# A change to a kernel

A Trainium2 kernel in raw Bass. Each change is traced through the code before it is run; then its result is given, and at the end why.

## The inputs

From the reference program:

~~~python
kernel_name = 'mk_flamingo_gated_d4_seqx_r8_b5ca84'
~~~

The reference program's inputs, by name, type and shape:

~~~text
x: float32 [4, 256, 256]
ctx_1024: float32 [4, 256, 128]
fside_BxSx2_0: float32 [4, 256, 2]
g_xattn: float32 [4]
g_ffn: float32 [4]
L0_xattn_in_proj_w: float32 [256, 128]
L0_xattn_conv_w: float32 [256, 1, 4]
L0_xattn_conv_b: float32 [256]
L0_xattn_x_proj_w: float32 [40, 256]
L0_xattn_dt_proj_w: float32 [256, 8]
L0_xattn_dt_proj_b: float32 [256]
L0_xattn_A_log: float32 [256, 16]
L0_xattn_D: float32 [256]
L0_ffn_gate_weight: float32 [16, 256]
L0_ffn_expert_bias: float32 [16]
L0_ffn_gate_proj: float32 [16, 128, 256]
L0_ffn_up_proj: float32 [16, 128, 256]
L0_ffn_down_proj: float32 [16, 256, 128]
L0_ffn_shared_gate: float32 [128, 256]
L0_ffn_shared_up: float32 [128, 256]
L0_ffn_shared_down: float32 [256, 128]
L1_xattn_in_proj_w: float32 [256, 128]
L1_xattn_conv_w: float32 [256, 4]
L1_xattn_conv_b: float32 [256]
L1_xattn_x_proj_w: float32 [40, 256]
L1_xattn_dt_proj_w: float32 [256, 8]
L1_xattn_dt_proj_b: float32 [256]
L1_xattn_A_log: float32 [256, 16]
L1_xattn_D: float32 [256]
L1_ffn_w_gate_up: float32 [2048, 256]
L1_ffn_w_proj: float32 [256, 1024]
L2_xattn_Wq: float32 [256, 256]
L2_xattn_Wkv: float32 [128, 512]
L2_xattn_Wout: float32 [256, 256]
L2_xattn_bout: float32 [256]
L2_ffn_gate_w: float32 [256, 768]
L2_ffn_up_w: float32 [256, 768]
L2_ffn_down_w: float32 [768, 256]
L2_ffn_gate_scale: float32 [768]
L2_ffn_up_scale: float32 [768]
L2_ffn_down_scale: float32 [256]
L3_xattn_Wq: float32 [128, 128]
L3_xattn_bq: float32 [128]
L3_xattn_Wk: float32 [128, 128]
L3_xattn_bk: float32 [128]
L3_ffn_gate_w: float32 [16, 256]
L3_ffn_w1: float32 [16, 176, 256]
L3_ffn_w2: float32 [16, 256, 176]
L3_ffn_w3: float32 [16, 176, 256]
L3_ffn_sw1: float32 [352, 256]
L3_ffn_sw2: float32 [256, 352]
L3_ffn_sw3: float32 [352, 256]
~~~

## The kernel

This version passes the check below. Parts that the changes do not touch are left out, as marked.

~~~python
from contextlib import ExitStack
import numpy as np
import concourse.bass as bass
from concourse import mybir
ALU = mybir.AluOpType
ACT = mybir.ActivationFunctionType
F32 = mybir.dt.float32
BF16 = mybir.dt.bfloat16
I32 = mybir.dt.int32
AX = mybir.AxisListType
P = 128
BATCH = 4
SEQ = 256
TOK = BATCH * SEQ
NT = TOK // P
DIM = 256
DC = DIM // P
CTX = 128
HALF = TOK // 2
# ... lines 20 to 24 left out
NEXP = 16
HEADS = 32
HD = 8
# ... lines 28 to 31 left out
TWO_PI = 2 * np.pi
# ... lines 33 to 39 left out
for _f in FFN:
    _f["cols"] = _f["units"] * _f["width"]
# ... lines 42 to 49 stand in the diff
for _c, _w in COLS:
    COL_AT[_c] = (_n, _w)
# ... lines 52 to 59 left out
def flamingo(nc, a, out, stop_after):
    with ExitStack() as ctx:
# ... lines 62 to 65 left out
        X = sb("X", [P, NT, DIM])
        Z = sb("Z", [P, NT, DIM])
        ZT = sb("ZT", [P, DC, TOK])
        ctxT = sb("ctxT", [P, TOK])
        cols = sb("cols", [P, NCOLS])
        ident = sb("ident", [P, P])
# ... lines 72 to 76 left out
        WGU = 12672
        W = sb("W", [P, WGU + 6400])
        M = sb("M", [P, 19656])
        N = sb("N", [P, 4096])
        ps = ctx.enter_context(nc.psum_tensor("ps", [P, 8, 512], F32))
        dbl_dram = [nc.dram_tensor(f"dbl_scratch{l}", (2 * NSTATE, TOK), F32, kind="Internal").ap() for l in (0, 1)]
        def col(name):
            at, w = COL_AT[name]
            return cols[:, at:at + w]
        class Region:
            def __init__(self, tensor):
                self.tensor, self.at = tensor, 0
            def take(self, n):
                self.at += n
                assert self.at <= self.tensor.shape[1], self.at
                return self.tensor[:, self.at - n:self.at]
# ... lines 93 to 133 left out
        gscale = m.take(96)
        gscale_b = m.take(48).bitcast(BF16)
# ... lines 136 to 158 stand in the diff
        f8s = m.take(1536 + DIM)
        m = Region(M)
        q3 = m.take(TOK)
        k3 = m.take(TOK)
        e3 = m.take(BATCH * 2 * SEQ).rearrange("p (b q k) -> p b q k", b=BATCH, q=2)
        att3T = m.take(BATCH * 2 * SEQ).rearrange("p (b k q) -> p b k q", b=BATCH, k=2)
# ... lines 165 to 167 left out
        def S(name):
            if name not in sems:
                sems[name] = sem(name)
            return sems[name]
        names = ["ld_x", "ld_ctx", "ld_cols", "ld_mw", "ld_w0", "tanh_done", "dve_chain", "pool_chain", "act_chain",
                 "ln_mv", "ln_rstd", "z_done", "zt_tr", "zt_done",
                 "inproj", "xpad_done", "conv_done", "u_done", "xdbl_ps", "xdbl_done", "dbl_out", "dtps", "sp_in", "sp_abs",
                 "sp_exp", "sp_ln", "delta_done", "du_done", "a_done", "dA_rdy", "dBu_rdy", "h_rdy", "hC_rdy", "y_acc",
                 "taps", "acur", "silu2_done", "dA1_rdy", "dBu1_rdy", "h1_rdy", "hC1_rdy", "y1_acc", "sz_done", "yg_done", "y_tr", "xm_done", "out_done", "bc0", "bc1", "fin",
# ... lines 177 to 183 stand in the diff
            S(n)
        block = ctx.enter_context(nc.Block())
        def ln_vector(dve, link, k):
            for t in range(NT):
                nc.vector.bn_stats(stats[:, t, :], X[:, t, :]).then_inc(S("dve_chain"), 1)
# ... lines 189 to 193 left out
            for t in range(NT):
                nc.vector.tensor_scalar(Z[:, t, :], X[:, t, :], mv[:, t, 0:1], rstd[:, t:t + 1],
                                        ALU.subtract, ALU.mult).then_inc(S("z_done"), 1)
        def ln_gpsimd(pool, link, k):
            pool.wait_ge(S("ln_mv"), NT * (k + 1))
            link(nc.gpsimd.tensor_scalar(vpe[:], mv[:, :, 1], LN_EPS, None, ALU.add))
            nc.gpsimd.tensor_tensor(rstd[:], vpe[:], col("mhalf"), ALU.pow).then_inc(S("ln_rstd"), 1)
# ... lines 201 to 210 left out
        def ln_scalar(act, k, kt):
            for half in range(2):
                for c in range(DC):
                    act.wait_ge(S("zt_tr"), 4 * kt + 2 * half + c + 1)
                    nc.scalar.activation(ZT[:, c, half * HALF:(half + 1) * HALF], ps[:, 4 + 2 * half + c, :],
                                         ACT.Copy).then_inc(S("zt_done"), 1)
# ... lines 217 to 219 left out
        def load_rows(sp, l, n, par):
            for dst, row in ((Bb, n[0]), (Cb, n[1])) if isinstance(n, tuple) else ((Bb, n), (Cb, n + NSTATE)):
                src = dbl_dram[l][row, :] if isinstance(row, int) else dbl_dram[l][bass.ds(row, 1), :]
                src = src.rearrange("(o n) -> o n", o=1) if isinstance(row, int) else src
                sp.dma_start(dst[:, par, :], src.to_broadcast([P, TOK])).then_inc(S(f"bc{par}"), 16)
# ... lines 225 to 421 left out
            def steps(i, first):
                for par in range(2):
                    pool.wait_ge(S(f"bc{par}"), 32 + i * 32)
                    for t in range(2):
                        if not (first and par == 0):
                            pool.wait_ge(S("h_rdy"), i * 4 + 2 * par + t - 1)
                        nc.gpsimd.tensor_tensor(dBu[:, t, :], du[0][:, t, :], Bb[:, par, :],
                                                ALU.mult).then_inc(S("dBu_rdy"), 1)
# ... lines 430 to 434 left out
            def steps(i, first):
                for par in range(2):
                    for t in range(2):
                        g = i * 4 + 2 * par + t
                        dve.wait_ge(S("dA_rdy"), g + 1)
                        dve.wait_ge(S("dBu_rdy"), g + 1)
                        if not (first and par == 0):
                            dve.wait_ge(S("hC_rdy"), g - 1)
                        nc.vector.tensor_tensor_scan(hst[:, t, :], dA[:, t, :], dBu[:, t, :], 0.0,
                                                     ALU.mult, ALU.add).then_inc(S("h_rdy"), 1)
                    dve.wait_ge(S(f"bc{par}"), 32 + i * 32)
                    for t in range(2):
                        g = i * 4 + 2 * par + t
                        dve.wait_ge(S("h_rdy"), g + 1)
                        if not (first and par == 0):
                            dve.wait_ge(S("y_acc"), g - 1)
                        nc.vector.tensor_tensor(hC[:, t, :], hst[:, t, :], Cb[:, par, :],
                                                ALU.mult).then_inc(S("hC_rdy"), 1)
# ... lines 453 to 566 left out
                nc.gpsimd.tensor_tensor(inv[:, par:par + 1], sumsq[:, par:par + 1], col("rms_eps"), ALU.add).then_inc(S("pool_chain"), 1)
                pool.wait_ge(S("pool_chain"), at + 1)
                nc.gpsimd.tensor_tensor(inv[:, par:par + 1], inv[:, par:par + 1], col("mhalf")[:, 0:1],
                                        ALU.pow).then_inc(S("pool_chain"), 1)
# ... lines 571 to 600 left out
            def body(i, par, first):
                t = i * 2 + par
                pe.wait_ge(S("ztt_rdy"), zbase + (t + 1) * per_tile)
                for s in range(nu):
                    if not (first and s < 2):
                        pe.wait_ge(S("h_done"), UNIT_BASE[f] + t * nu + s - 1)
                    for c in range(DC):
                        last = nc.tensor.matmul(ps[:, UBANK[(par * nu + s) % 2], 0:2 * w],
                                                ztt[:, par, c, :], gu[:, c, s, :], start=(c == 0), stop=(c == DC - 1))
                    last.then_inc(S("up_done"), 1)
                    if s < 3 and not first:
                        turn_down(t - 1, 1 - par, nu + s)
                    turn_down(t, par, s)
            def tail(t):
                for s in range(3):
                    turn_down(t, 1, nu + s)
# ... lines 617 to 621 left out
            def evacuate(t, par, s):
                if f == 1 and s == nu + 1:
                    act.wait_ge(S("h_done"), UNIT_BASE[f] + (t + 1) * nu)
                    if not (isinstance(t, int) and t < 2):
                        act.wait_ge(S("inv_done"), t - 1)
                    nc.scalar.activation(square, hidden(f, par)[:, 0:spec["cols"]], ACT.Square, scale=spec["cols"] ** -0.5,
                                         accum_out=sumsq[:, par:par + 1]).then_inc(S("sq_done"), 1)
                for c in slots[s][1]:
                    k = min(P, spec["cols"] - c * P)
                    act.wait_ge(S("tr_done"), CHUNK_BASE[f] + t * nch + c + 1)
                    nc.scalar.activation(hT[0:k, c % 4, :], ps[0:k, TBANK[(par * nch + c) % 2], 0:P],
                                         ACT.Copy).then_inc(S("hT_done"), 1)
            def body(i, par, first):
                t = i * 2 + par
                if f == 0:
                    mamba1_columns(act, t)
                for s in range(nu):
                    act.wait_ge(S("up_done"), UNIT_BASE[f] + t * nu + s + 1)
                    func, scale = (ACT.Tanh, 0.5) if f == 0 else (ACT.Silu, 1.0)
                    nc.scalar.activation(sg[:, (par * nu + s) % 2, 0:w], ps[:, UBANK[(par * nu + s) % 2], 0:w],
                                         func, scale=scale).then_inc(S("silu_done"), 1)
                    if s < 3 and not first:
                        evacuate(t - 1, 1 - par, nu + s)
                    evacuate(t, par, s)
                    if f == 0 and s < 16 and s % 4 < 2:
                        mamba1_scalar(act, t, s)
            def tail(t):
                for s in range(3):
                    evacuate(t, 1, nu + s)
# ... lines 651 to 663 left out
            def body(i, par, first):
                t = i * 2 + par
                for s in range(nu):
                    dve.wait_ge(S("silu_done"), UNIT_BASE[f] + t * nu + s + 1)
                    slot = (par * nu + s) % 2
                    hv = hidden(f, par)[:, s * w:(s + 1) * w]
                    if f == 0:
                        nc.vector.scalar_tensor_tensor(sg[:, slot, 0:w], sg[:, slot, 0:w], 1.0, ps[:, UBANK[slot], 0:w],
                                                       ALU.add, ALU.mult).then_inc(S("silu2_done"), 1)
                        dve.wait_ge(S("silu2_done"), t * nu + s + 1)
                    if f in (0, 3):
                        nc.vector.scalar_tensor_tensor(hv, sg[:, slot, 0:w], cwt[:, par, s:s + 1],
                                                       ps[:, UBANK[slot], w:2 * w], ALU.mult,
                                                       ALU.mult).then_inc(S("h_done"), 1)
                    else:
                        nc.vector.tensor_tensor(hv, sg[:, slot, 0:w], ps[:, UBANK[slot], w:2 * w],
                                                ALU.mult).then_inc(S("h_done"), 1)
                    if s == 2 and not first:
                        update(t - 1, 1 - par)
                    if f == 0 and s:
                        mamba1_vector(dve, t, s - 1)
# ... lines 685 to 723 left out
        def router_vector(dve, link, r):
# ... lines 725 to 759 left out
            else:
# ... lines 761 to 764 left out
                mx = sm[:, 0:NT].rearrange("p (t o) -> p t o", o=1).to_broadcast([P, NT, NEXP])
# ... lines 766 to 769 left out
                rc = sm[:, 2 * NT:3 * NT].rearrange("p (t o) -> p t o", o=1).to_broadcast([P, NT, NEXP])
# ... lines 771 to 773 left out
        def ternary_vector(dve, link):
# ... lines 775 to 787 left out
            nc.vector.tensor_tensor(tq2, wb, tq1, ALU.add).then_inc(S("wq_done"), 1)
        psb = ps[:].rearrange("p b n -> p (b n)").bitcast(BF16).rearrange("p (b n) -> p b n", b=8)
        def ternary_tensor(pe):
            pe.wait_ge(S("wq_done"), 1)
            for bank in range(6):
                for k in range(8):
                    if bank < 4:
                        at = ((bank % 2) * 8 + k) * DIM + (bank // 2) * P
                    else:
                        at = 4096 + (bank - 4) * 1024 + k * P
                    last = nc.tensor.transpose(psb[:, bank, k * P:(k + 1) * P], tq2[:, at:at + P], identb)
                last.then_inc(S("wq_tr"), 1)
        def ternary_scalar(act):
            _, gu, dn = ffn_views(1)
            for bank in range(6):
                act.wait_ge(S("wq_tr"), bank + 1)
                dst = gu[:, bank // 2, :, (bank % 2) * P:(bank % 2 + 1) * P] if bank < 4 else \
                    dn[:, 0:8, (bank - 4) * P:(bank - 3) * P]
                nc.scalar.activation(dst, psb[:, bank, :].rearrange("p (k n) -> p k n", k=8), ACT.Copy).then_inc(S("w1_rdy"), 1)
        def fp8_vector(dve, link):
            dve.wait_ge(S("ld_f2"), 64)
            for at, n, sat, in ((0, 3072, 0), (WGU, 1536, 1536)):
# ... lines 810 to 813 left out
                link(nc.vector.tensor_tensor(w, w, c, ALU.add))
                link(nc.vector.tensor_tensor(w, w, c, ALU.subtract))
                if at == 0:
                    w4 = w.rearrange("p (c n) -> p c n", c=DC)
                    sc_ = f8s[:, 0:1536].rearrange("p (o n) -> p o n", o=1).to_broadcast([P, DC, 1536])
                else:
# ... lines 820 to 825 stand in the diff
            lo = TWO_PI - hi
            magic = 1.5 * 2.0 ** 23
# ... lines 828 to 834 stand in the diff
                link(nc.vector.scalar_tensor_tensor(dst, turns, -lo, dst, ALU.mult, ALU.add))
# ... lines 836 to 854 stand in the diff
                nc.scalar.activation(dst, dst, ACT.Sin).then_inc(S("trig"), 1)
            act.wait_ge(S("ld_a2"), 128)
            for g in range(4):
# ... lines 858 to 863 stand in the diff
                for t in range(2):
# ... lines 865 to 868 left out
            for c in range(2):
                for x, w in enumerate((wk2, wks2)):
                    for half in range(2):
                        last = nc.tensor.matmul(ps[:, 4 * c + 2 * x + half, :], w[:, c * P:(c + 1) * P],
                                                ctxT[:, half * HALF:(half + 1) * HALF], start=True, stop=True)
# ... lines 874 to 880 stand in the diff
                            last = nc.tensor.matmul(ps[:, 4 * c + 2 * x + half, :], w[:, z, c * P:(c + 1) * P],
# ... lines 882 to 997 stand in the diff
            att2 = att.rearrange("p t h n -> p t (h n)")
# ... lines 999 to 1004 left out
            for g in range(4):
                pe.wait_ge(S("att_T"), 2 * (g // 2) + 2)
                for t in range(2):
                    for c in range(DC):
                        last = nc.tensor.matmul(ps[:, 4 + g, t * DIM:(t + 1) * DIM],
                                                ZT[:, c, (2 * g + t) * P:(2 * g + t + 1) * P], wo2[:, c, :],
# ... lines 1011 to 1017 stand in the diff
                    nc.scalar.activation(ZT[:, c, half * HALF:(half + 1) * HALF], ps[:, 2 * half + c, :],
                                         ACT.Copy).then_inc(S("att_T"), 1)
        def attn2_out_vector(dve, link):
# ... lines 1021 to 1027 stand in the diff
                nc.vector.scalar_tensor_tensor(xv, tmp, tanh_g[:, 2:3], xv, ALU.mult, ALU.add).then_inc(S("a2_done"), 1)
                dve.wait_ge(S("a2_done"), g + 1)
        def attn3_tensor(pe):
            pe.wait_ge(S("ld_a3"), 32)
            for x, w in enumerate((wq3, wk3)):
# ... lines 1033 to 1061 left out
        def attn3_scalar(act):
            for x, (dst, bias) in enumerate(((q3, "bq3"), (k3, "bk3"))):
                act.wait_ge(S("qk3"), x + 1)
                nc.scalar.activation(dst, ps[:, 2 * x:2 * x + 2, :].rearrange("p a n -> p (a n)"), ACT.Identity,
                                     bias=col(bias)).then_inc(S("qk3_rdy"), 1)
            for b in range(BATCH):
                act.wait_ge(S("mx3"), b + 1)
                for q in range(2):
                    nc.scalar.activation(e3[:, b, q, :], ps[:, 4 + b, q * SEQ:(q + 1) * SEQ], ACT.Exp,
                                         bias=nm3[:, 2 * b + q:2 * b + q + 1],
# ... lines 1072 to 1075 left out
        def attn3_vector(dve, link):
            for b in range(BATCH):
                dve.wait_ge(S("s3"), b + 1)
                nc.vector.tensor_reduce(nm3[:, 2 * b:2 * b + 2], ps[:, 4 + b, :].rearrange("p (q k) -> p q k", q=2), AX.X,
                                        ALU.max, negate=True).then_inc(S("mx3"), 1)
            for b in range(BATCH):
                dve.wait_ge(S("e3_done"), 2 * b + 2)
                link(nc.vector.reciprocal(rcp3[:, 2 * b:2 * b + 2], sum3[:, 2 * b:2 * b + 2]))
                rc = rcp3[:, 2 * b:2 * b + 2].rearrange("p (q o) -> p q o", o=1).to_broadcast([P, 2, SEQ])
                nc.vector.tensor_tensor(e3[:, b], e3[:, b], rc, ALU.mult).then_inc(S("n3"), 1)
        def attn3_out_vector(dve):
            for b in range(BATCH):
                dve.wait_ge(S("y3"), b + 1)
                xv = X[:, 2 * b:2 * b + 2, :].rearrange("p a n -> p (a n)")
                nc.vector.scalar_tensor_tensor(xv, ps[:, 4 + b, :], tanh_g[:, 3:4], xv, ALU.mult,
                                               ALU.add).then_inc(S("a3_done"), 1)
            dve.wait_ge(S("a3_done"), 4)
        class Link:
            def __init__(self, eng, s):
                self.eng, self.s, self.count = eng, s, 0
            def __call__(self, ins):
                self.count += 1
                ins.then_inc(self.s, 1)
                self.eng.wait_ge(self.s, self.count)
        @block.sync
        def _(sp):
# ... lines 1102 to 1108 left out
            sp.dma_start(ident[:], a["ident"]).then_inc(S("ld_cols"), 16)
            sp.dma_start(X[:], a["x"]).then_inc(S("ld_x"), 16)
# ... lines 1111 to 1117 left out
            _, gu, dn = ffn_views(0)
            sp.dma_start(gu, a["gu0"]).then_inc(S("ld_w0"), 16)
            sp.dma_start(dn, a["dn0"]).then_inc(S("ld_w0"), 16)
            mamba1_sync(sp)
# ... lines 1122 to 1135 stand in the diff
            sp.dma_start(wq3, a["wq3"]).then_inc(S("ld_a3"), 16)
            sp.dma_start(wk3, a["wk3"]).then_inc(S("ld_a3"), 16)
            _, gu, dn = ffn_views(3)
            sp.dma_start(gu, a["gu3"]).then_inc(S("ld_w3"), 16)
            sp.dma_start(dn, a["dn3"]).then_inc(S("ld_w3"), 16)
            sp.wait_ge(S("x_done"), 4 * NT)
            sp.dma_start(out, X[:]).then_inc(S("out_done"), 16)
            sp.wait_ge(S("out_done"), 16)
        @block.scalar
        def _(act):
            act.wait_ge(S("ld_cols"), 32)
            nc.scalar.activation(tanh_g[:], col("tg"), ACT.Tanh).then_inc(S("tanh_done"), 1)
# ... lines 1148 to 1150 left out
            act.wait_ge(S("y_tr"), BATCH)
# ... lines 1152 to 1173 left out
        def _(pool):
# ... lines 1175 to 1192 left out
        def _(pe):
# ... lines 1194 to 1205 left out
            pe.wait_ge(S("xm_done"), 2 * BATCH)
            ternary_tensor(pe)
            pe.wait_ge(S("w1_rdy"), 6)
            ln_tensor(pe, 3, 1)
            ffn_tensor(pe, 1)
            pe.wait_ge(S("x_done"), 2 * NT)
# ... lines 1212 to 1215 left out
            pe.wait_ge(S("a2_done"), 4)
# ... lines 1217 to 1219 left out
            pe.wait_ge(S("x_done"), 3 * NT)
# ... lines 1221 to 1227 left out
        def _(dve):
# ... lines 1229 to 1245 left out
            ln_vector(dve, link, 3)
# ... lines 1247 to 1252 stand in the diff
            fp8_vector(dve, link)
# ... lines 1254 to 1261 left out
def lay_out(i):
    def rows(w):
# ... lines 1264 to 1266 left out
    a["x"] = np.ascontiguousarray(i["x"].reshape(NT, P, DIM).transpose(1, 0, 2))
    a["ctxT"] = np.ascontiguousarray(i["ctx_1024"].reshape(TOK, CTX).T)
    a["ident"] = np.eye(P, dtype=f32)
    chan = np.arange(P)
    parts = {
# ... lines 1272 to 1281 stand in the diff
        n = f"L{l}_xattn_"
        two = lambda v: v.reshape(2, P, -1).transpose(1, 0, 2).reshape(P, -1)
        parts[f"conv_w{l}"] = two(i[n + "conv_w"].reshape(DIM, DCONV))
        parts[f"conv_b{l}"] = two(i[n + "conv_b"])
        parts[f"dt_b{l}"] = two(i[n + "dt_proj_b"])
# ... lines 1287 to 1304 left out
    a["dn0"] = rows(d0)
    def naturals(w):
        return np.ascontiguousarray(w.reshape(-1, P, w.shape[1]).transpose(1, 0, 2).reshape(P, -1))
    a["gu1"] = naturals(i["L1_ffn_w_gate_up"])
# ... lines 1309 to 1314 stand in the diff
    a["wk2"], a["wks2"] = np.ascontiguousarray(wk), np.ascontiguousarray(wk[:, swap])
    a["wv2"] = np.ascontiguousarray(i["L2_xattn_Wkv"][:, DIM:])
    a["wo2"] = rows(i["L2_xattn_Wout"])
    a["bout2"] = i["L2_xattn_bout"][None, :]
# ... lines 1319 to 1344 left out
~~~

## The check

Each version is built for the chip and then run in the instruction-level simulator with its race detector on. The run must end, and the outputs must be finite and agree with the reference within bounds. A version can fail by a data race, a semaphore race, a deadlock, NaN or inf, wrong values, a read of memory that it has not written, or a refusal by the build. The simulator fills memory that was never written with NaN and refuses most reads of bytes that still belong to an earlier tile. The race detector takes semaphore waits and drains, with what follows from them, as order. Queue order serves between TensorE's matmuls and transposes, except in the row-tile case below; on another engine it does not order a compute instruction's write after an earlier compute instruction's read, whatever the distance. It also counts as data races, when nothing orders them, two engines on one PSUM bank and 32-partition quadrant, reads included; two matmuls from different row tiles of one tiling mode into one bank and quadrant; and two Pool instructions in which different Q7 cores both read or both write the same 16 partitions, the cores being counted from each operand's start partition. A wait on an engine's compute instruction covers its earlier compute instructions. Most reads of SBUF or PSUM bytes last written under another tensor's name are refused, padding included.

## Change 1, to the kernel above

~~~diff
--- before.py
+++ after.py
@@ -42,8 +42,8 @@
     _f["chunks"] = -(-_f["cols"] // P)
 UNIT_BASE = [sum(NT * f["units"] for f in FFN[:k]) for k in range(5)]
 CHUNK_BASE = [sum(NT * f["chunks"] for f in FFN[:k]) for k in range(5)]
-COLS = [("tg", 8), ("freq", 1), ("sign", 1), ("headmask", 16), ("bq3", 1), ("bk3", 1),
-        ("ebias", 16), ("mhalf", 8), ("rms_eps", 1)]
+COLS = [("tg", 8), ("freq", 1), ("sign", 1), ("bq3", 1), ("bk3", 1),
+        ("ebias", 16), ("mhalf", 8), ("ones", 8), ("rms_eps", 1)]
 for _l in (0, 1):
     COLS += [(f"conv_w{_l}", 2 * DCONV), (f"conv_b{_l}", 2), (f"dt_b{_l}", 2), (f"alog{_l}", 2 * NSTATE), (f"D{_l}", 2)]
 COL_AT, _n = {}, 0
@@ -136,23 +136,31 @@
         gthr = m.take(96)
         identb = m.take(64).bitcast(BF16)
         m = Region(M)
-        posc = N[:, 0:TOK]
-        cosT = m.take(TOK)
-        sinT = m.take(TOK)
-        qrot = m.take(2 * TOK).rearrange("p (c n) -> p c n", c=2)
-        krot = m.take(2 * TOK).rearrange("p (c n) -> p c n", c=2)
+        kst = m.take(HEADS * TOK // 2).bitcast(BF16).rearrange("p (h n) -> p h n", h=HEADS)
         vaug = m.take(NT * HEADS * (HD + 1)).rearrange("p (t h n) -> p t h n", t=NT, h=HEADS)
-        prob = m.take(BATCH * 2 * SEQ).rearrange("p (b q k) -> p b q k", b=BATCH, q=2)
-        probT = m.take(BATCH * 2 * SEQ).rearrange("p (b k q) -> p b k q", b=BATCH, k=2)
-        km = m.take(2 * TOK).rearrange("p (r n) -> p r n", r=2)
+        wo2 = m.take(2 * DIM).rearrange("p (c n) -> p c n", c=2)
+        bout2 = m.take(DIM)
+        m = Region(W)
+        qst = m.take(HEADS * TOK // 2).bitcast(BF16).rearrange("p (h n) -> p h n", h=HEADS)
         att = m.take(NT * DIM).rearrange("p (t h n) -> p t h n", t=NT, h=HEADS)
         negmax = m.take(2 * 8).rearrange("p (r n) -> p r n", r=2)
         orcp = m.take(2 * 8).rearrange("p (r n) -> p r n", r=2)
+        mrest = m.take(8)
+        mparts = m.take(24).bitcast(BF16).rearrange("p (r n) -> p r n", r=2)
+        mrows = m.take(P).bitcast(BF16).rearrange("p (r n) -> p r n", r=2)
+        identb2 = m.take(64).bitcast(BF16)
+        probT = N[:].rearrange("p (r b k q) -> p r b k q", r=2, b=BATCH, k=2)
+        m = Region(M)
+        m.at = HEADS * TOK // 4
+        posc, cosT, sinT, turns, swp, rest = (m.take(TOK) for _ in range(6))
         wq2 = m.take(2 * DIM).rearrange("p (c n) -> p c n", c=2)
         wqs2 = m.take(2 * DIM).rearrange("p (c n) -> p c n", c=2)
         wk2, wks2, wv2 = m.take(DIM), m.take(DIM), m.take(DIM)
-        wo2 = m.take(2 * DIM).rearrange("p (c n) -> p c n", c=2)
-        bout2 = m.take(DIM)
+        assert m.at <= HEADS * TOK // 2
+        rot = W[:, 8192:8192 + 2 * TOK].rearrange("p (r n) -> p r n", r=2)
+        parts = N[:, 0:3 * TOK].bitcast(BF16).rearrange("p (r i n) -> p r i n", r=2, i=3)
+        parts_dram = [nc.dram_tensor(f"parts_scratch{x}", (3, P, TOK), BF16, kind="Internal").ap() for x in range(4)]
+        max_dram = nc.dram_tensor("max_scratch", (HEADS, 3 * NT, P), BF16, kind="Internal").ap()
         m = Region(M)
         m.at = 2 * 3168 + 1024
         f8c = m.take(4608)
@@ -177,7 +185,8 @@
                  "ztt_rdy", "up_done", "silu_done", "h_done", "tr_done", "hT_done", "y_done", "x_done", "sq_done", "inv_done",
                  "logits", "scores", "cw_done", "rt_in",
                  "ld_m1", "ld_t", "wq_done", "wq_tr", "w1_rdy", "ld_a2", "trig_in", "trig", "kproj", "qproj", "vproj", "v_rdy",
-                 "k_rdy", "q_rdy", "km_rdy", "s_done", "mx_done", "e_done", "t_done", "pt_done", "av_done", "rc_done",
+                 "rot_rdy", "part1", "rest", "part2", "parts_rdy", "parts_out0", "parts_out1", "stack0", "stack1", "ones",
+                 "s_done", "mx_done", "m_chain", "mrow_out0", "mrow_out1", "mrow_in0", "mrow_in1", "st_done", "e_done", "av_done", "rc_done",
                  "o_used", "att_tr", "att_T", "oproj", "a2_done", "ld_f2", "w2_rdy", "ld_a3", "qk3", "qk3_rdy", "s3", "mx3",
                  "e3_done", "n3", "t3", "att3_rdy", "y3", "a3_done", "ld_w3"]
         for n in names:
@@ -820,6 +829,8 @@
                     w4 = w.rearrange("p (c n) -> p c n", n=DIM)
                     sc_ = f8s[:, 1536:].rearrange("p (o n) -> p o n", o=1).to_broadcast([P, 6, DIM])
                 nc.vector.tensor_tensor(w4, w4, sc_, ALU.mult).then_inc(S("w2_rdy"), 1)
+        SPLIT = 9 * HD
+        DEEP = SPLIT + 3
         def attn2_vector_prep(dve, link):
             dve.wait_ge(S("ld_a2"), 128)
             hi = float(np.float32(6.28125))
@@ -828,7 +839,6 @@
             lim = 3.1415925
             link(nc.vector.tensor_scalar(posc, posc, col("freq"), None, ALU.mult))
             for k, dst in enumerate((sinT, cosT)):
-                turns = km[:, 0, :]
                 link(nc.vector.tensor_scalar(turns, posc, 1.0 / TWO_PI, 0.25 * k, ALU.mult, ALU.add))
                 link(nc.vector.tensor_scalar(turns, turns, magic, magic, ALU.add, ALU.subtract))
                 link(nc.vector.scalar_tensor_tensor(dst, turns, -hi, posc, ALU.mult, ALU.add))
@@ -836,19 +846,42 @@
                 if k:
                     link(nc.vector.tensor_scalar(dst, dst, np.pi / 2, None, ALU.add))
                 nc.vector.tensor_scalar(dst, dst, lim, -lim, ALU.min, ALU.max).then_inc(S("trig_in"), 1)
+            link(nc.vector.memset(vaug[:, :, :, HD:HD + 1], 1.0))
             dve.wait_ge(S("trig"), 2)
             link(nc.vector.tensor_scalar(sinT, sinT, col("sign"), None, ALU.mult))
-            link(nc.vector.memset(vaug[:, :, :, HD:HD + 1], 1.0))
-            for x, (dst, got, ready) in enumerate(((krot, "kproj", "k_rdy"), (qrot, "qproj", "q_rdy"))):
-                for c in range(2):
-                    dve.wait_ge(S(got), c + 1)
-                    b4 = 4 * c
-                    raw = ps[:, b4:b4 + 2, :].rearrange("p a n -> p (a n)")
-                    swapped = ps[:, b4 + 2:b4 + 4, :].rearrange("p a n -> p (a n)")
-                    link(nc.vector.tensor_tensor(dst[:, c, :], raw, cosT, ALU.mult))
-                    link(nc.vector.tensor_tensor(km[:, 1, :], swapped, sinT, ALU.mult))
-                    nc.vector.tensor_tensor(dst[:, c, :], dst[:, c, :], km[:, 1, :], ALU.add).then_inc(S(ready), 1)
-                    dve.wait_ge(S(ready), c + 1)
+        def rotate(dve, link, x):
+            c, got = x % 2, ("kproj", "qproj")[x // 2]
+            dve.wait_ge(S(got), c + 1)
+            raw = ps[:, 4 * c:4 * c + 2, :].rearrange("p a n -> p (a n)")
+            swapped = ps[:, 4 * c + 2:4 * c + 4, :].rearrange("p a n -> p (a n)")
+            link(nc.vector.tensor_tensor(rot[:, c, :], raw, cosT, ALU.mult))
+            link(nc.vector.tensor_tensor(swp, swapped, sinT, ALU.mult))
+            nc.vector.tensor_tensor(rot[:, c, :], rot[:, c, :], swp, ALU.add).then_inc(S("rot_rdy"), 1)
+        def split_vector(dve, x):
+            c = x % 2
+            dve.wait_ge(S("rot_rdy"), x + 1)
+            dve.wait_ge(S("part1"), x + 1)
+            if x:
+                dve.wait_ge(S("parts_rdy"), x)
+            nc.vector.tensor_tensor(rest, rot[:, c, :], parts[:, c, 0, :], ALU.subtract).then_inc(S("rest"), 1)
+            dve.wait_ge(S("rest"), x + 1)
+            dve.wait_ge(S("part2"), x + 1)
+            nc.vector.tensor_tensor(parts[:, c, 2, :], rest, parts[:, c, 1, :], ALU.subtract).then_inc(S("parts_rdy"), 1)
+        def split_scalar(act, x):
+            c = x % 2
+            act.wait_ge(S("rot_rdy"), x + 1)
+            if x >= 2:
+                act.wait_ge(S(f"parts_out{c}"), 16)
+            nc.scalar.activation(parts[:, c, 0, :], rot[:, c, :], ACT.Copy).then_inc(S("part1"), 1)
+            act.wait_ge(S("rest"), x + 1)
+            nc.scalar.activation(parts[:, c, 1, :], rest, ACT.Copy).then_inc(S("part2"), 1)
+        def attn2_vector_split(dve, link):
+            for x in range(5):
+                if x < 4:
+                    rotate(dve, link, x)
+                if x:
+                    split_vector(dve, x - 1)
+            link(nc.vector.tensor_copy(identb2, ident[:]))
         def attn2_scalar_prep(act):
             for k, dst in enumerate((sinT, cosT)):
                 act.wait_ge(S("trig_in"), k + 1)
@@ -858,6 +891,8 @@
                 act.wait_ge(S("vproj"), g + 1)
                 nc.scalar.activation(vaug[:, 2 * g:2 * g + 2, :, 0:HD],
                                      ps[:, g, :].rearrange("p (t h n) -> p t h n", t=2, h=HEADS), ACT.Copy).then_inc(S("v_rdy"), 1)
+            for x in range(4):
+                split_scalar(act, x)
         def attn2_tensor_prep(pe):
             pe.wait_ge(S("ld_a2"), 128)
             for g in range(4):
@@ -874,7 +909,7 @@
                 last.then_inc(S("kproj"), 1)
             pe.wait_ge(S("zt_done"), 12)
             for c in range(2):
-                pe.wait_ge(S("k_rdy"), c + 1)
+                pe.wait_ge(S("rot_rdy"), c + 1)
                 for x, w in enumerate((wq2, wqs2)):
                     for half in range(2):
                         for z in range(DC):
@@ -882,116 +917,208 @@
                                                     ZT[:, z, half * HALF:(half + 1) * HALF], start=(z == 0),
                                                     stop=(z == DC - 1))
                 last.then_inc(S("qproj"), 1)
-            pe.wait_ge(S("q_rdy"), 2)
-        def heads(eng, body, tail):
-            body(0, 0, 0, True)
-            body(0, 0, 1, False)
-            with eng.Fori(1, 8) as i:
-                body(0, i, 0, False)
-                body(0, i, 1, False)
-            with eng.Fori(0, 8) as i:
-                body(1, i, 0, False)
-                body(1, i, 1, False)
-            tail(HEADS - 1)
+            pe.wait_ge(S("rot_rdy"), 4)
+        def attn2_stacks_sync(sp):
+            for x in range(4):
+                sp.wait_ge(S("parts_rdy"), x + 1)
+                sp.dma_start(parts_dram[x].rearrange("i p n -> p i n"), parts[:, x % 2]).then_inc(S(f"parts_out{x % 2}"), 16)
+            for c in range(2):
+                sp.wait_ge(S(f"parts_out{c}"), 32)
+                for stack, x in ((qst, 2 + c), (kst, c)):
+                    for i in range(3):
+                        for j in range(3):
+                            src = parts_dram[x][i if x >= 2 else j].rearrange("(h d) n -> d h n", d=HD)
+                            at = (3 * i + j) * HD
+                            sp.dma_start(stack[at:at + HD, 16 * c:16 * c + 16, :], src).then_inc(S(f"stack{c}"), 16)
+                if c == 0:
+                    sp.wait_ge(S("parts_rdy"), 4)
+            sp.dma_start(M[SPLIT:DEEP, 0:HEADS * TOK // 2], a["ones"].to_broadcast([3, HEADS * TOK // 2])).then_inc(S("ones"), 16)
+        LAG = 6
+        AHEAD = LAG // 2
+        STEPS = HEADS // 2
+        def steps(eng, body, last_row, middle, tail):
+            for s in range(AHEAD + 2):
+                body(s, True, s >= AHEAD)
+            with eng.Fori(AHEAD + 2, STEPS // 2) as s:
+                body(s, True, True)
+            middle()
+            with eng.Fori(STEPS // 2, STEPS) as s:
+                body(s, True, True)
+            last_row()
+            with eng.Fori(STEPS, STEPS + AHEAD) as s:
+                body(s, False, True)
+            tail()
+        known = lambda s: isinstance(s, int)
+        def turn_count(s, j, k):
+            return k + 1 if known(s) and s == 0 and j == 0 and k < 2 else s * 10 + (5 * j + k)
+        def attn2_maxima_sync(sp):
+            def rows_out(s, j, done):
+                sp.wait_ge(S("mx_done"), done)
+                dst = max_dram[2 * s + j] if known(s) else \
+                    max_dram[bass.ds(s * 2 + j, 1)].rearrange("o r n -> (o r) n")
+                sp.dma_start(dst, mrows[0:3 * NT, j, :]).then_inc(S(f"mrow_out{j}"), 16)
+            def rows_in(s, j, landed, before):
+                sp.wait_ge(S(f"mrow_out{j}"), landed)
+                if before is not None:
+                    sp.wait_ge(S(f"mrow_in{j}"), before)
+                h = 2 * s + j if known(s) else s * 2 + j
+                src = max_dram[h] if known(s) else max_dram[bass.ds(h, 1)].rearrange("o r n -> (o r) n")
+                src = src.rearrange("(i t) n -> i (t n)", i=3)
+                dst = qst[SPLIT:DEEP, h, :] if known(s) else qst[SPLIT:DEEP, bass.ds(h, 1), :].rearrange("p o n -> p (o n)")
+                sp.dma_start(dst, src).then_inc(S(f"mrow_in{j}"), 16)
+            rows_out(0, 0, 7)
+            rows_in(0, 0, 16, None)
+            rows_out(0, 1, 12)
+            rows_out(1, 0, 17)
+            rows_in(0, 1, 16, None)
+            with sp.Fori(1, STEPS - 1) as s:
+                odd, even, landed, before = (sp.snap(s * 10 + 12), sp.snap(s * 10 + 17), sp.snap(s * 16 + 16),
+                                             sp.snap(s * 16))
+                rows_in(s, 0, landed, before)
+                rows_out(s, 1, odd)
+                rows_out(sp.snap(s + 1), 0, even)
+                rows_in(s, 1, landed, before)
+            landed = 16 * STEPS
+            rows_in(STEPS - 1, 0, landed, landed - 16)
+            rows_out(STEPS - 1, 1, 5 * HEADS)
+            rows_in(STEPS - 1, 1, landed, landed - 16)
         def attn2_gpsimd(pool):
-            pool.wait_ge(S("k_rdy"), 2)
-            pool.wait_ge(S("q_rdy"), 2)
-            def body(c, i, par, first):
-                h = i * 2 + (16 * c + par)
-                if not (c == 0 and isinstance(i, int)):
-                    pool.wait_ge(S("s_done"), (h - 1) * 4)
-                hh = i * 2 + par
-                mask = col("headmask")[:, hh:hh + 1] if isinstance(hh, int) else col("headmask")[:, bass.ds(hh, 1)]
-                nc.gpsimd.tensor_tensor(km[:, par, :], krot[:, c, :], mask.to_broadcast([P, TOK]), ALU.mult).then_inc(S("km_rdy"), 1)
-            heads(pool, body, lambda h: None)
+            def split_maxima(s, j, first):
+                pool.wait_ge(S("mx_done"), turn_count(s, j, 4))
+                if not first:
+                    pool.wait_ge(S("s_done"), turn_count(s, j, 2) - 5)
+                nm, p = negmax[:, j, :], [mparts[:, j, i * 8:(i + 1) * 8] for i in range(3)]
+                at = s * 8 + 4 * j
+                nc.gpsimd.tensor_tensor(p[0], nm, col("ones"), ALU.mult).then_inc(S("m_chain"), 1)
+                pool.wait_ge(S("m_chain"), at + 1)
+                nc.gpsimd.tensor_tensor(mrest, nm, p[0], ALU.subtract).then_inc(S("m_chain"), 1)
+                pool.wait_ge(S("m_chain"), at + 2)
+                nc.gpsimd.tensor_tensor(p[1], mrest, col("ones"), ALU.mult).then_inc(S("m_chain"), 1)
+                pool.wait_ge(S("m_chain"), at + 3)
+                nc.gpsimd.tensor_tensor(p[2], mrest, p[1], ALU.subtract).then_inc(S("m_chain"), 1)
+            for j in range(2):
+                split_maxima(0, j, True)
+            with pool.Fori(1, STEPS) as s:
+                for j in range(2):
+                    split_maxima(s, j, False)
         def attn2_tensor(pe):
             pe.wait_ge(S("v_rdy"), 4)
-            def turn(h, par, b):
-                pe.wait_ge(S("e_done"), (h * 4 + b) * 2 + 2)
-                if not (b < 2 and isinstance(h, int) and h == 0):
-                    pe.wait_ge(S("pt_done"), h * 4 + b - 1)
+            pe.wait_ge(S("stack0"), 18 * 16)
+            pe.wait_ge(S("ones"), 16)
+            def at_head(stack, rows, s, j, lo, hi):
+                h = s * 2 + j
+                return stack[0:rows, h, lo:hi] if known(s) else \
+                    stack[0:rows, bass.ds(h, 1), lo:hi].rearrange("p o n -> p (o n)")
+            def scores(s, j, b):
+                k = b + b // 2
+                first = known(s) and s == 0 and j == 0
+                if not (first and b < 2):
+                    pe.wait_ge(S("mx_done"), {2: 2, 3: 1}[b] if first else turn_count(s, j, k) - 2)
                 for q in range(2):
+                    last = nc.tensor.matmul(ps[:, (5 * j + k) % 2, q * SEQ:(q + 1) * SEQ],
+                                            at_head(qst, SPLIT, s, j, b * SEQ + q * P, b * SEQ + (q + 1) * P),
+                                            at_head(kst, SPLIT, s, j, b * SEQ, (b + 1) * SEQ), start=True, stop=True)
+                last.then_inc(S("s_done"), 1)
+            def turn_maxima(s, j, mx, bank):
+                pe.wait_ge(S("m_chain"), s * 8 + 4 * j)
+                pe.wait_ge(S("mx_done"), mx)
+                nc.tensor.transpose(psb[0:3 * NT, bank, 0:P], mparts[:, 1 - j, :], identb2).then_inc(S("s_done"), 1)
+            def turned_scores(s, j, r):
+                if r == 0:
+                    pe.wait_ge(S(f"mrow_in{j}"), s * 16 + 16)
+                if not (known(s) and s == 0 and j == 0):
+                    pe.wait_ge(S("e_done"), s * 4 + (2 * j + r - 1))
+                for b in (2 * r, 2 * r + 1):
                     for k in range(2):
-                        last = nc.tensor.transpose(ps[:, 4 + b % 2, (2 * k + q) * P:(2 * k + q + 1) * P],
-                                                   prob[:, b, q, k * P:(k + 1) * P], ident[:])
-                last.then_inc(S("t_done"), 1)
-            def weigh(h, par, b):
-                pe.wait_ge(S("pt_done"), h * 4 + b + 1)
-                if b == 0 and not (isinstance(h, int) and h < 2):
-                    pe.wait_ge(S("o_used"), h - 1)
-                for q in range(2):
-                    o = ps[:, 6 + par, (2 * b + q) * (HD + 1):(2 * b + q + 1) * (HD + 1)]
-                    for k in range(2):
-                        v = vaug[:, 2 * b + k, h, :] if isinstance(h, int) else \
-                            vaug[:, 2 * b + k, bass.ds(h, 1), :].rearrange("p o n -> p (o n)")
-                        last = nc.tensor.matmul(o, probT[:, b, k, q * P:(q + 1) * P], v, start=(k == 0), stop=(k == 1))
-                if b == 3:
+                        last = nc.tensor.matmul(ps[:, 2 + b, k * SEQ:(k + 1) * SEQ],
+                                                at_head(kst, DEEP, s, j, b * SEQ + k * P, b * SEQ + (k + 1) * P),
+                                                at_head(qst, DEEP, s, j, b * SEQ, (b + 1) * SEQ), start=True, stop=True)
+                last.then_inc(S("st_done"), 1)
+            def weigh(s, j, r):
+                pe.wait_ge(S("e_done"), s * 4 + (2 * j + r + 1))
+                if r == 0 and not (known(s) and s == 0):
+                    pe.wait_ge(S("o_used"), s * 2 + (j - 1))
+                h = s * 2 + j
+                for b in (2 * r, 2 * r + 1):
+                    for q in range(2):
+                        o = ps[:, 6 + j, (2 * b + q) * (HD + 1):(2 * b + q + 1) * (HD + 1)]
+                        for k in range(2):
+                            v = vaug[:, 2 * b + k, h, :] if known(s) else \
+                                vaug[:, 2 * b + k, bass.ds(h, 1), :].rearrange("p o n -> p (o n)")
+                            last = nc.tensor.matmul(o, probT[:, j, b, k, q * P:(q + 1) * P], v, start=(k == 0), stop=(k == 1))
+                if r == 1:
                     last.then_inc(S("av_done"), 1)
-            def body(c, i, par, first):
-                h = i * 2 + (16 * c + par)
-                pe.wait_ge(S("km_rdy"), h + 1)
-                for b in range(BATCH):
-                    if not first:
-                        pe.wait_ge(S("e_done"), (h * 4 + b - 3) * 2)
-                    for q in range(2):
-                        last = nc.tensor.matmul(ps[:, b, q * SEQ:(q + 1) * SEQ],
-                                                qrot[:, c, b * SEQ + q * P:b * SEQ + (q + 1) * P],
-                                                km[:, par, b * SEQ:(b + 1) * SEQ], start=True, stop=True)
-                    last.then_inc(S("s_done"), 1)
-                    if not first:
-                        turn(h - 1, 1 - par, b)
-                        if b:
-                            weigh(h - 1, 1 - par, b - 1)
-                if not first:
-                    weigh(h - 1, 1 - par, 3)
-            def tail(h):
-                for b in range(BATCH):
-                    turn(h, 1, b)
-                    if b:
-                        weigh(h, 1, b - 1)
-                weigh(h, 1, 3)
-            heads(pe, body, tail)
+            def body(s, maxima, values):
+                e = s - AHEAD
+                for j in range(2):
+                    before = (e, 0) if j else (e - 1, 1)
+                    for r in range(2):
+                        if maxima:
+                            scores(s, j, 2 * r)
+                            scores(s, j, 2 * r + 1)
+                            if r == 0 and not (known(s) and s == 0 and j == 0):
+                                turn_maxima(s, j, turn_count(s, j, 2) - 2, j)
+                        if values:
+                            turned_scores(e, j, r)
+                            if not (known(e) and e == 0 and j == 0):
+                                weigh(*before, r)
+            def tail():
+                for r in range(2):
+                    weigh(STEPS - 1, 1, r)
+            steps(pe, body, lambda: turn_maxima(STEPS, 0, 5 * HEADS - 1, 0),
+                  lambda: pe.wait_ge(S("stack1"), 18 * 16), tail)
         def attn2_scalar(act):
-            def body(c, i, par, first):
-                h = i * 2 + (16 * c + par)
-                for b in range(BATCH):
-                    act.wait_ge(S("mx_done"), h * 4 + b + 1)
-                    if not first:
-                        act.wait_ge(S("t_done"), h * 4 + b - 3)
-                    for q in range(2):
-                        nc.scalar.activation(prob[:, b, q, :], ps[:, b, q * SEQ:(q + 1) * SEQ], ACT.Exp,
-                                             bias=negmax[:, par, 2 * b + q:2 * b + q + 1]).then_inc(S("e_done"), 1)
-            heads(act, body, lambda h: None)
+            def body(s, maxima, values):
+                if not values:
+                    return
+                e = s - AHEAD
+                for j in range(2):
+                    for r in range(2):
+                        act.wait_ge(S("st_done"), e * 4 + (2 * j + r + 1))
+                        if r == 0 and not (known(e) and e == 0):
+                            act.wait_ge(S("av_done"), e * 2 + (j - 1))
+                        nc.scalar.activation(probT[:, j, 2 * r:2 * r + 2].rearrange("p b k q -> p (b k q)"),
+                                             ps[:, 2 + 2 * r:4 + 2 * r, :].rearrange("p b n -> p (b n)"), ACT.Exp,
+                                             scale=1.0 / np.sqrt(HD)).then_inc(S("e_done"), 1)
+            steps(act, body, lambda: None, lambda: None, lambda: None)
         def attn2_vector(dve):
-            def evacuate(h, par, b):
-                dve.wait_ge(S("t_done"), h * 4 + b + 1)
-                if not (isinstance(h, int) and h == 0) and b == 0:
-                    dve.wait_ge(S("av_done"), h)
-                nc.vector.tensor_copy(probT[:, b].rearrange("p k q -> p (k q)"), ps[:, 4 + b % 2, :]).then_inc(S("pt_done"), 1)
-            def output(h, par):
-                dve.wait_ge(S("av_done"), h + 1)
-                o = ps[:, 6 + par, 0:8 * (HD + 1)].rearrange("p (t n) -> p t n", t=8)
-                nc.vector.reciprocal(orcp[:, par, :], o[:, :, HD]).then_inc(S("rc_done"), 1)
-                dve.wait_ge(S("rc_done"), h + 1)
-                dst = att[:, :, h, :] if isinstance(h, int) else att[:, :, bass.ds(h, 1), :].rearrange("p t o n -> p t (o n)")
-                rc = orcp[:, par, :].rearrange("p (t o) -> p t o", o=1).to_broadcast([P, 8, HD])
+            def maximum(s, j, b):
+                k = b + b // 2
+                if b == 0 and not (known(s) and s == 0):
+                    dve.wait_ge(S("m_chain"), s * 8 + (4 * j - 4))
+                dve.wait_ge(S("s_done"), turn_count(s, j, k))
+                nc.vector.tensor_reduce(negmax[:, j, 2 * b:2 * b + 2],
+                                        ps[:, (5 * j + k) % 2, :].rearrange("p (q k) -> p q k", q=2), AX.X, ALU.max,
+                                        negate=True).then_inc(S("mx_done"), 1)
+            def row_out(s, j, turned):
+                dve.wait_ge(S("s_done"), turned)
+                if not (known(s) and s * 2 + j < 3):
+                    dve.wait_ge(S(f"mrow_out{1 - j}"), s * 16 + (0 if j else -16))
+                nc.vector.tensor_copy(mrows[0:3 * NT, 1 - j, :], psb[0:3 * NT, j, 0:P]).then_inc(S("mx_done"), 1)
+            def output(s, j):
+                dve.wait_ge(S("av_done"), s * 2 + (j + 1))
+                h = s * 2 + j
+                o = ps[:, 6 + j, 0:NT * (HD + 1)].rearrange("p (t n) -> p t n", t=NT)
+                nc.vector.reciprocal(orcp[:, j, :], o[:, :, HD]).then_inc(S("rc_done"), 1)
+                dve.wait_ge(S("rc_done"), s * 2 + (j + 1))
+                dst = att[:, :, h, :] if known(s) else att[:, :, bass.ds(h, 1), :].rearrange("p t o n -> p t (o n)")
+                rc = orcp[:, j, :].rearrange("p (t o) -> p t o", o=1).to_broadcast([P, NT, HD])
                 nc.vector.tensor_tensor(dst, o[:, :, 0:HD], rc, ALU.mult).then_inc(S("o_used"), 1)
-            def body(c, i, par, first):
-                h = i * 2 + (16 * c + par)
-                for b in range(BATCH):
-                    dve.wait_ge(S("s_done"), h * 4 + b + 1)
-                    nc.vector.tensor_reduce(negmax[:, par, 2 * b:2 * b + 2],
-                                            ps[:, b, :].rearrange("p (q k) -> p q k", q=2), AX.X, ALU.max,
-                                            negate=True).then_inc(S("mx_done"), 1)
-                    if not first:
-                        evacuate(h - 1, 1 - par, b)
-                if not first:
-                    output(h - 1, 1 - par)
-            def tail(h):
-                for b in range(BATCH):
-                    evacuate(h, 1, b)
-                output(h, 1)
-            heads(dve, body, tail)
+            def body(s, maxima, values):
+                e = s - AHEAD
+                for j in range(2):
+                    for b in range(BATCH):
+                        if maxima:
+                            maximum(s, j, b)
+                        if b == 1:
+                            if maxima and not (known(s) and s == 0 and j == 0):
+                                row_out(s, j, turn_count(s, j, 2))
+                            if values and not (known(e) and e == 0):
+                                output(e - 1, j)
+            def tail():
+                for j in range(2):
+                    output(STEPS - 1, j)
+            steps(dve, body, lambda: row_out(STEPS, 0, 5 * HEADS), lambda: None, tail)
             dve.wait_ge(S("o_used"), HEADS)
         def attn2_out_tensor(pe):
             pe.wait_ge(S("o_used"), HEADS)
@@ -1011,7 +1138,6 @@
                                                 start=(c == 0), stop=(c == DC - 1))
                 last.then_inc(S("oproj"), 1)
         def attn2_out_scalar(act):
-            act.wait_ge(S("q_rdy"), 2)
             for half in range(2):
                 for c in range(DC):
                     act.wait_ge(S("att_tr"), 2 * half + c + 1)
@@ -1021,7 +1147,7 @@
             for g in range(4):
                 dve.wait_ge(S("oproj"), g + 1)
                 bo = bout2.rearrange("p (o n) -> p o n", o=1).to_broadcast([P, 2, DIM])
-                tmp = prob[:, 0].rearrange("p q k -> p (q k)")
+                tmp = N[:, 0:512]
                 link(nc.vector.tensor_tensor(tmp.rearrange("p (t n) -> p t n", t=2),
                                              ps[:, 4 + g, :].rearrange("p (t n) -> p t n", t=2), bo, ALU.add))
                 xv = X[:, 2 * g:2 * g + 2, :].rearrange("p a n -> p (a n)")
@@ -1122,14 +1248,16 @@
             sp.wait_ge(S("xm_done"), 2 * BATCH)
             sp.dma_start(nat[:, 0:4096], a["gu1"]).then_inc(S("ld_t"), 16)
             sp.dma_start(nat[:, 4096:6144], a["dn1"]).then_inc(S("ld_t"), 16)
-            sp.wait_ge(S("x_done"), 2 * NT)
+            sp.wait_ge(S("w1_rdy"), 6)
             for dst, n in ((posc, "pos"), (wq2, "wq2"), (wqs2, "wqs2"), (wk2, "wk2"), (wks2, "wks2"), (wv2, "wv2"),
                            (wo2, "wo2"), (bout2, "bout2")):
                 sp.dma_start(dst, a[n] if n != "bout2" else a[n].to_broadcast([P, DIM])).then_inc(S("ld_a2"), 16)
+            attn2_stacks_sync(sp)
+            attn2_maxima_sync(sp)
             _, gu, dn = ffn_views(2)
+            sp.wait_ge(S("st_done"), 2 * 28)
             sp.dma_start(gu, a["gu2"]).then_inc(S("ld_f2"), 16)
             sp.dma_start(dn, a["dn2"]).then_inc(S("ld_f2"), 16)
-            sp.wait_ge(S("a2_done"), 4)
             sp.dma_start(f8s[:, 0:1536], a["gus2"].to_broadcast([P, 1536])).then_inc(S("ld_f2"), 16)
             sp.dma_start(f8s[:, 1536:], a["dns2"].to_broadcast([P, DIM])).then_inc(S("ld_f2"), 16)
             sp.wait_ge(S("x_done"), 3 * NT)
@@ -1247,6 +1375,7 @@
             ffn_vector(dve, 1)
             ln_vector(dve, link, 4)
             attn2_vector_prep(dve, link)
+            attn2_vector_split(dve, link)
             attn2_vector(dve)
             attn2_out_vector(dve, link)
             ln_vector(dve, link, 5)
@@ -1272,10 +1401,9 @@
         "tg": np.broadcast_to(np.concatenate([i["g_xattn"], i["g_ffn"]]), (P, 8)),
         "freq": (10000.0 ** (-((chan % 4) // 2) / 2.0)).astype(f32)[:, None],
         "sign": np.where(chan % 2 == 0, -1.0, 1.0).astype(f32)[:, None],
-        "headmask": (chan[:, None] // HD == np.arange(16)[None, :]).astype(f32) * f32(1 / np.sqrt(HD)),
         "bq3": i["L3_xattn_bq"][:, None], "bk3": i["L3_xattn_bk"][:, None],
         "ebias": np.broadcast_to(i["L0_ffn_expert_bias"], (P, NEXP)),
-        "mhalf": np.full((P, 8), -0.5, f32),
+        "mhalf": np.full((P, 8), -0.5, f32), "ones": np.ones((P, 8), f32),
         "rms_eps": np.full((P, 1), RMS_EPS, f32),
     }
     for l in (0, 1):
@@ -1309,6 +1437,7 @@
     a["dn1"] = naturals(i["L1_ffn_w_proj"])
     swap = np.arange(DIM) ^ 1
     a["pos"] = np.ascontiguousarray(i["fside_BxSx2_0"].reshape(TOK, 2).T[(chan % HD) // 4])
+    a["ones"] = np.full((1, HEADS * TOK // 2), 0x3F803F80, np.uint32).view(f32)
     a["wq2"] = rows(i["L2_xattn_Wq"])
     a["wqs2"] = rows(np.ascontiguousarray(i["L2_xattn_Wq"][:, swap]))
     wk = i["L2_xattn_Wkv"][:, :DIM]
~~~

### Trace

1. Hunks in order.
 - COLS: `headmask` goes, `ones` (8) comes.
 - Layout: `kst` at M[0:16384], then `vaug` to 18688, `wo2` to 19200, `bout2` to 19456. `qst` at W[0:16384], then `att` to 18432 and small tiles to 18688. `probT` is all of N. Temporaries from M[8192]; `rot` at W[8192:10240]; `parts` at N[0:3072]. New DRAM scratch.
 - Semaphores: k_rdy, q_rdy, km_rdy, t_done and pt_done go; rot_rdy, part1, stack0/1, m_chain, mrow_* and st_done come.
 - Prep: rotation, then a split into three bf16 parts.
 - `attn2_stacks_sync`, `attn2_maxima_sync`, and new gpsimd/tensor/scalar/vector bodies.
 - Output: an ACT wait goes, `tmp` moves to N.
 - SP: the a2 loads wait on `w1_rdy`, the f2 loads on `st_done` 56.

2. Space. M: 19456 of 19656. W: 16384+2048+16+16+8+24+128+64 = 18688 of 19072. Temporaries: 8192 + 6·1024 + 1024 + 768 = 16128, under the 16384 assert. N: 2·4·2·256 = 4096. All fit.

3. Loads moved ahead of `x_done`. Could M[8192:16128] or M[18688:19456] still be in use by FFN 1? `w1_rdy` 6 covers the ternary buffers: DVE made `tq2`, PE transposed it, ACT evacuated. The FFN workspace lines are left out; the fp8 region's start, `m.at = 2 * 3168 + 1024` = 7360, fits a workspace ending there. No printed line shows an overlap.

4. Rotation and split. `rotate(1)` writes `swp` after rotate 0's add read it; the link on its first multiply completes after that add, so the wait covers it. `rotate(2)` rewrites `rot[:,0]`: `split_vector(0)` has waited for part1 ≥ 1 and rest ≥ 1. `rest` is rewritten for x after `parts_rdy` x, itself behind `part2`. ACT rewrites `parts[:,0]` at x=2 after `parts_out0` 16, and the second DMA on that semaphore needs `parts_rdy` 3, so the wait is unambiguous. PE writes the q projection into banks 4c after `rot_rdy` c+1. Ordered.

5. Stacks over live temporaries. The x loop passes `parts_rdy` 4 before any stack DMA. That covers DVE, ACT's part1/part2 and PE's projections, hence `rot`, cosT, `rest` and the weights. FFN 1's weights in W are read before kproj, which precedes rot_rdy. c=0 needs parts_out0 = 32, c=1 needs parts_out1 = 32. There are 18 DMAs each, and PE waits 288. Row block 3i+j holds q part i and k part j: all nine products. The ones go in rows 72:75 as bf16 pairs 0x3F80.

6. Score banks. k = 0,1,3,4 with a turn at 2, bank (5j+k)%2. Head 0 has no turn, so counts are 1,2,3,4; head 1 gives 5,6,7(turn),8,9; (1,0,0) gives 10 = turn_count. DVE runs b0, b1, row, b2, b3, the same sequence. Reuse: (0,0,b=2) in bank 1 waits mx 2; (0,0,b=3) in bank 0 waits 1; (0,1,k=0) waits 3, head 0's k=3 in bank 1. The turn at (0,1) waits 5; count 9 waits 7, the row copy. The last turn waits 159 and is count 160, which `row_out(STEPS, 0, 160)` meets.

7. Maxima split. Pool waits mx 4, 9, …; reuse of `mparts[:,j]` waits turn_count(s,j,2)−5, the transpose of head h−2. For s=1, j=0 that is 12−5 = 7, head 0's turn. `negmax` reuse at (1,0) waits m_chain 4, head 0 done. `mrest` is rewritten after the wait on p[0], which covers the earlier read. Pool operands lie in SBUF. The transpose is bf16 to bf16, 24 output partitions in quadrant 0, all read after being written.

8. Row DMAs. Head 0's row is mx 7, head 1's 12, head 2's 17: `rows_out(0,0,7)`, 12, 17. In the loop odd = 10s+12 and even = 10s+17; at s=14 these are 152 and 157. Last is 160. `mrows` slot reuse: head index 3 waits mrow_out0 ≥ 16, the last waits mrow_out1 ≥ 240; both are the previous use. `rows_in` waits for the landed store and its predecessor. Row order (i t) with t=2b+q gives token t·128+p. Correct.

9. Values. Use m = 4e+2j+r takes banks 2+2r, 3+2r and waits e_done m−1, the use m−2. First use follows rot_rdy 4. ACT rewrites `probT[:,j]` after av_done h−1. Its first write over `parts` follows PE's wait on `ones`, which SP issues after parts_out1 32. Banks 6+j wait o_used h−1. Each accumulating pair is adjacent.

10. Could the pipeline lock? PE at s needs mrow_in of head 2(s−3)+j. The SP path to `rows_in(s-3,1)` needs mx 10(s−3)+17, the turn at (s−2,1), which PE has passed. DVE's `output(e-1,1)` at (s,1,b=1) needs PE's weigh at (s,0,r=1), whose scores need only earlier DVE counts. At the end `last_row` runs before s=16, so rows_in(15,1) gets 160. `weigh(15,1)` needs o_used 30, output(14,1) at s=18. No cycle.

11. Early f2 loads. 56 means heads 0–27 have been read. By the printed (0, 3072) and (WGU, 1536), gu takes W[0:3072], heads 0–5, and dn takes W[12672:14208], heads 24–27. f8s is M[11968:13760], heads 23–26 of `kst`. The stack and row DMAs there landed before PE's reads. ld_f2 still totals 64.

12. Removed waits. ACT's q_rdy wait protected ZT; att_tr comes from PE after its q projections. `tmp` in N is written after oproj, behind PE's probT reads. `vaug` ones and values are disjoint columns.

13. Numerics. The scores stay unscaled, the negated max is added by three rows, and Exp scales by 1/√8. Three bf16 parts hold about 24 bits, so loss is slight.

14. Weighing: no fault found. The riskiest access is loading gu2, dn2 and f8s into stacks still in use; `sp.wait_ge(S("st_done"), 2 * 28)` closes it exactly. The residual doubt is the unseen FFN workspace under the early a2 loads. The version should pass.

Verdict before the run: it passes the check (chance of passing: 77 in 100).

### Result

The version passed the check.

## Why change 1 passed

A near version failed with a semaphore race:

~~~text
SemaphoreRace: PE (I-4216) waits for semaphore $191 mrow_in0 >= 16, which can be met by SP (I-259) (incremented it to 16) and also by SP (I-259) (incremented it to 48): on hardware the wait may pass after either.
~~~

From that version to this one:

~~~diff
--- before.py
+++ after.py
@@ -958,6 +958,8 @@
                     max_dram[bass.ds(s * 2 + j, 1)].rearrange("o r n -> (o r) n")
                 sp.dma_start(dst, mrows[0:3 * NT, j, :]).then_inc(S(f"mrow_out{j}"), 16)
-            def rows_in(s, j, landed):
+            def rows_in(s, j, landed, before):
                 sp.wait_ge(S(f"mrow_out{j}"), landed)
+                if before is not None:
+                    sp.wait_ge(S(f"mrow_in{j}"), before)
                 h = 2 * s + j if known(s) else s * 2 + j
                 src = max_dram[h] if known(s) else max_dram[bass.ds(h, 1)].rearrange("o r n -> (o r) n")
@@ -966,13 +968,19 @@
                 sp.dma_start(dst, src).then_inc(S(f"mrow_in{j}"), 16)
             rows_out(0, 0, 7)
-            with sp.Fori(0, STEPS - 1) as s:
-                odd, even, landed = sp.snap(s * 10 + 12), sp.snap(s * 10 + 17), sp.snap(s * 16 + 16)
-                rows_in(s, 0, landed)
+            rows_in(0, 0, 16, None)
+            rows_out(0, 1, 12)
+            rows_out(1, 0, 17)
+            rows_in(0, 1, 16, None)
+            with sp.Fori(1, STEPS - 1) as s:
+                odd, even, landed, before = (sp.snap(s * 10 + 12), sp.snap(s * 10 + 17), sp.snap(s * 16 + 16),
+                                             sp.snap(s * 16))
+                rows_in(s, 0, landed, before)
                 rows_out(s, 1, odd)
                 rows_out(sp.snap(s + 1), 0, even)
-                rows_in(s, 1, landed)
-            rows_in(STEPS - 1, 0, 16 * STEPS)
+                rows_in(s, 1, landed, before)
+            landed = 16 * STEPS
+            rows_in(STEPS - 1, 0, landed, landed - 16)
             rows_out(STEPS - 1, 1, 5 * HEADS)
-            rows_in(STEPS - 1, 1, 16 * STEPS)
+            rows_in(STEPS - 1, 1, landed, landed - 16)
         def attn2_gpsimd(pool):
             def split_maxima(s, j, first):
~~~

The weak place is `mrow_in{j}`: every second head's maxima row is loaded into `qst` on one semaphore, while PE reads three steps behind. At `s = 3` PE waits for `mrow_in0` 16, head 0's load. By then the turn at (2,1) has been issued, and its copy makes mx 27, which releases `rows_out(2, 0)`. So SP can already have reached the loads of heads 2 and 4, for which nothing waits on PE's use of head 0.

The near version issued each load after `mrow_out{j}` alone. Its message says that PE's wait for 16 can be met by I-259 at 16 and also at 48: the loop's first and third trips on `mrow_in0`. The Trainium skill's DMA page says that a DMA's 16 engine increments finish independently, and that two DMAs in flight on one semaphore can fill each other's count.

Here `sp.wait_ge(S(f"mrow_in{j}"), before)` makes SP see the previous load's full count before it issues the next. With `before` = 16s, load s starts only at 16s, so each multiple of 16 has one maker. The peeled first loads pass `None` because nothing precedes them. The other semaphores are safe by their own waits: `rows_in` waits for each `mrow_out{j}` store before the next, and `stack0` is awaited only at its total, 18·16 = 288.

The trace in hindsight. The forecast was right. Step 8 holds the deciding fact in one clause: "`rows_in` waits for the landed store and its predecessor". It did not ask what PE's wait could take without that predecessor, and step 14 named the f2 loads as the riskiest access instead; the near run puts the danger on `mrow_in0`.

The counts 56, 152, 157, 160, 240 and 288 and the space totals agree with the code.

Step 3 rested on left-out FFN workspace lines. Step 11 took the f2 destinations from `fp8_vector`, since `ffn_views` is left out. The pass settles both for the checker; no chip run is shown.

To carry over. When a change loads data in a loop on one DMA semaphore and the consumer lags by several trips, check that each next load is ordered after the previous load's full count, as by a wait in the issuer, or after the consumer's wait for that count; with neither, an intermediate wait can be met by the wrong DMA.
